# A change to a kernel

A Trainium2 kernel in Tile. Each change is traced through the code before it is run; then its result is given, and at the end why.

## The inputs

From the reference program:

~~~python
kernel_name = 'mk_conv_seq_d2_conv_nhwc256_a2aab9'
def setup_inputs(seed: int = 0):
    np.random.seed(seed)
    _w = jnp.asarray
    def _rec_inputs():
        import jax
        import jax.numpy as jnp
        _gk = jax.random.key(seed)
        x = -0.0002928 + 1 * jax.random.normal(jax.random.fold_in(_gk, 1), (4, 64, 64, 256), jnp.float32)
        return x
    x = _rec_inputs()
    def _L0_conv_setup():
        import jax, jax.numpy as jnp
        import numpy as np
        C = 256
        CQK = C // 8
        key = jax.random.key(seed)
        ks = jax.random.split(key, 8)
        B, H, W = (4, 64, 64)
        inputs = jax.random.normal(ks[0], (B, H, W, C), dtype=jnp.float32)
        s = 1.0 / np.sqrt(C)
        Wq = jax.random.normal(ks[1], (C, CQK), dtype=jnp.float32) * s
        bq = jnp.zeros((CQK,), dtype=jnp.float32)
        Wk = jax.random.normal(ks[2], (C, CQK), dtype=jnp.float32) * s
        bk = jnp.zeros((CQK,), dtype=jnp.float32)
        Wv = jax.random.normal(ks[3], (C, C), dtype=jnp.float32) * s
        bv = jnp.zeros((C,), dtype=jnp.float32)
        gamma = jnp.float32(0.7)
        return {'inputs': inputs, 'Wq': Wq, 'bq': bq, 'Wk': Wk, 'bk': bk, 'Wv': Wv, 'bv': bv, 'gamma': gamma}
    _L0_conv_all = _L0_conv_setup()
    _L0_conv_in = {k: v for k, v in _L0_conv_all.items() if k in ('Wq', 'bq', 'Wk', 'bk', 'Wv', 'bv', 'gamma', )}
    del _L0_conv_all
    def _L1_conv_setup():
        import jax, jax.numpy as jnp
        import numpy as np
        B, H, W, C = (4, 64, 64, 256)
        CQK, CV = (C // 8, C // 2)
        key = jax.random.key(seed)
        ks = jax.random.split(key, 5)
        s = lambda cin: 1.0 / np.sqrt(cin)
        return {'x': jax.random.normal(ks[0], (B, H, W, C), jnp.float32), 'Wf': jax.random.normal(ks[1], (C, CQK), jnp.float32) * s(C), 'bf': jnp.zeros((CQK,), jnp.float32), 'Wg': jax.random.normal(ks[2], (C, CQK), jnp.float32) * s(C), 'bg': jnp.zeros((CQK,), jnp.float32), 'Wh': jax.random.normal(ks[3], (C, CV), jnp.float32) * s(C), 'bh': jnp.zeros((CV,), jnp.float32), 'Wo': jax.random.normal(ks[4], (CV, C), jnp.float32) * s(CV), 'bo': jnp.zeros((C,), jnp.float32)}
    _L1_conv_all = _L1_conv_setup()
    _L1_conv_in = {k: v for k, v in _L1_conv_all.items() if k in ('Wf', 'bf', 'Wg', 'bg', 'Wh', 'bh', 'Wo', 'bo', )}
    del _L1_conv_all
    return {
        "x": x,
        "L0_conv_Wq": _L0_conv_in["Wq"],
        "L0_conv_bq": _L0_conv_in["bq"],
        "L0_conv_Wk": _L0_conv_in["Wk"],
        "L0_conv_bk": _L0_conv_in["bk"],
        "L0_conv_Wv": _L0_conv_in["Wv"],
        "L0_conv_bv": _L0_conv_in["bv"],
        "L0_conv_gamma": _L0_conv_in["gamma"],
        "L1_conv_Wf": _L1_conv_in["Wf"],
        "L1_conv_bf": _L1_conv_in["bf"],
        "L1_conv_Wg": _L1_conv_in["Wg"],
        "L1_conv_bg": _L1_conv_in["bg"],
        "L1_conv_Wh": _L1_conv_in["Wh"],
        "L1_conv_bh": _L1_conv_in["bh"],
        "L1_conv_Wo": _L1_conv_in["Wo"],
        "L1_conv_bo": _L1_conv_in["bo"],
    }
~~~

## The kernel

This version passes the check below. Parts that the changes do not touch are left out, as marked.

~~~python
from contextlib import ExitStack
import concourse.bass as bass
import concourse.tile as tile
from concourse import mybir
from concourse.masks import make_identity
from concourse._compat import with_exitstack
F32 = mybir.dt.float32
F32R = mybir.dt.float32r
I32 = mybir.dt.int32
AF = mybir.ActivationFunctionType
ALU = mybir.AluOpType
AX = mybir.AxisListType
P = 128
QB = 512
QB0 = 256
NT = QB // P
S = 32
DOWN = 2.0**-13
EPS = 2.0**-12
UP = 2.0**12
AHEAD = 3
OUT_AT = "5a 6b 11a 12b 13b 14b"
FIRST_OUT_AT = "2a 3a 5a 5b 5b 6b"
LATE_OUT_AT = "9b 10b 12b"
MOVED_AT = 1
KEEP, AHEAD_OF = 3, 1.0
Q_AHEAD = 6
VALUES_FROM = {7: 7 * 16 + 5, 6: 6 * 16 + 9}
VALUES_AT = [(0, ())] + [(2 * j - 2, (3, 7)) for j in range(1, 6)] + [(10, (1, 5, 9)), (13, (1, 5, 9))]
WIDE = 8
MANUAL_FROM = 8
SEEN_FROM, SEEN_EVERY = 17, 6
SPLIT1 = (0, 2, 4, 6, 8, 10, 12, 14)
MOVED_LAST = (2, 3, 4, 5, 6, 7, 8)
WHOLE_LAST = (12, 14)
MOVED_IMAGE = (2, 3, 5, 6, 8, 9, 11, 12)
MOVED_SUMS = (3, 5, 7, 9, 11, 14)
SUM_MIN, SUM_MAX, VALUE_MAX, GAMMA_MAX = 2.0**-64, 2.0**96, 2.0**16, 2.0**14
def general_path(tc, x, w0, w1, wo, bo, gamma, out):
    nc = tc.nc
    B, N, C = x.shape
    NCC, NB, NI = C // P, N // QB, N // (2 * P)
    D = w0[0].shape[1]
    CV = (w0[4].shape[1], w1[4].shape[1])
    with ExitStack() as ctx:
        const = ctx.enter_context(tc.tile_pool(name="g_const", bufs=1))
        data = ctx.enter_context(tc.tile_pool(name="g_data", bufs=1))
        work = ctx.enter_context(tc.tile_pool(name="g_work", bufs=2))
        ps_st = ctx.enter_context(tc.tile_pool(name="g_ps_st", bufs=2, space=bass.MemoryType.PSUM))
        ps_acc = ctx.enter_context(tc.tile_pool(name="g_ps_acc", bufs=1, space=bass.MemoryType.PSUM))
        ps_side = ctx.enter_context(tc.tile_pool(name="g_ps_side", bufs=2, space=bass.MemoryType.PSUM))
        ident = const.tile([P, P], F32, name="g_ident")
        make_identity(nc, ident)
        ones = const.tile([P, P], F32, name="g_ones")
        nc.vector.memset(ones, 1.0)
        sel = const.tile([P, P], F32, name="g_sel")
        nc.vector.memset(sel, 0.0)
# ... lines 58 to 60 left out
        for l, (q_w, q_b, k_w, k_b, v_w, v_b) in enumerate((w0, w1)):
# ... lines 62 to 64 left out
            ):
                w_sb = const.tile([P, NCC, P], F32, name=f"g_w{what}{l}")
                nc.vector.memset(w_sb, 0.0)
                b_sb = const.tile([P, 1], F32, name=f"g_b{what}{l}")
                nc.vector.memset(b_sb, 0.0)
                for g in (0, 64):
                    nc.vector.memset(b_sb[g + D : g + D + 1, :], extra)
                    nc.sync.dma_start(w_sb[:, :, g : g + D], w_dram.rearrange("(c p) d -> p c d", p=P))
                    nc.sync.dma_start(b_sb[g : g + D, :], b_dram.rearrange("(d o) -> d o", o=1))
                w_list.append(w_sb)
                b_list.append(b_sb)
            v_sb = const.tile([P, NCC, CV[l]], F32, name=f"g_wv{l}")
            nc.sync.dma_start(v_sb, v_w.rearrange("(c p) d -> p c d", p=P))
            wv.append(v_sb)
            vb_sb = const.tile([P, CV[l]], F32, name=f"g_bv{l}")
            nc.sync.dma_start(vb_sb, v_b.partition_broadcast(P))
            bv.append(vb_sb)
        wo_sb = const.tile([P, C], F32, name="g_wo")
        nc.sync.dma_start(wo_sb, wo)
        bo_sb = const.tile([P, C], F32, name="g_bo")
        nc.sync.dma_start(bo_sb, bo.partition_broadcast(P))
        gamma_sb = const.tile([P, 1], F32, name="g_gamma")
        nc.sync.dma_start(gamma_sb, gamma.partition_broadcast(P))
        def side_psum(name):
            return ps_side.tile([P, QB], F32, tag="g_side", name=name)
        with tc.For_i(0, B, 1, name="g_images") as b:
            xT = []
            for j in range(NB):
                x_nat = work.tile([P, NT, C], F32, tag="g_x_nat", name=f"g_x_nat_{j}")
                src = x[bass.ds(b, 1), j * QB : (j + 1) * QB, :].rearrange("b (t p) c -> p (b t) c", p=P)
                nc.sync.dma_start(x_nat, src)
                xT.append(data.tile([P, NCC, QB], F32, tag="g_xT", bufs=NB, name=f"g_xT_{j}"))
                for c in range(NCC):
                    ps = side_psum(f"g_psx_{j}_{c}")
                    for t in range(NT):
                        nc.tensor.transpose(ps[:, t * P : (t + 1) * P], x_nat[:, t, c * P : (c + 1) * P], ident)
                    nc.vector.tensor_copy(xT[j][:, c, :], ps)
            for l in range(2):
                q_t, k_t, v_t = [], [], []
                for j in range(NB):
                    for dst, w_sb, b_sb, what in ((q_t, wq[l], bq[l], "q"), (k_t, wk[l], bk[l], "k")):
                        dst.append(data.tile([P, QB], F32, tag=f"g_{what}", bufs=NB, name=f"g_{what}_{l}_{j}"))
                        ps = side_psum(f"g_ps{what}_{l}_{j}")
                        for c in range(NCC):
                            nc.tensor.matmul(ps, w_sb[:, c, :], xT[j][:, c, :], start=(c == 0), stop=(c == NCC - 1))
                        nc.scalar.activation(dst[j], ps, AF.Identity, bias=b_sb)
                    v_t.append(data.tile([P, NT, CV[l]], F32, tag=f"g_v{l}", bufs=NB, name=f"g_v_{l}_{j}"))
                    for t in range(NT):
                        ps = side_psum(f"g_psv_{l}_{j}_{t}")[:, : CV[l]]
                        for c in range(NCC):
                            tok = slice(t * P, (t + 1) * P)
                            nc.tensor.matmul(
                                ps, xT[j][:, c, tok], wv[l][:, c, :], start=(c == 0), stop=(c == NCC - 1)
                            )
                        nc.vector.tensor_add(v_t[j][:, t, :], ps, bv[l])
                for j in range(NB):
                    m8 = work.tile([P, NT, NB], F32, tag="g_m8", name=f"g_m8_{l}_{j}")
                    diag = work.tile([P, NT, P], F32, tag="g_diag", name=f"g_diag_{l}_{j}")
                    for t in range(NT):
# ... lines 124 to 130 left out
                        m = work.tile([P, 1], F32, tag="g_m", name=f"g_m_{l}_{j}_{t}")
# ... lines 132 to 136 left out
                    acc = ps_acc.tile([P, NCC, QB], F32, tag="g_acc", name=f"g_acc_{l}_{j}")
                    p_sum = work.tile([P, 2, QB], F32, tag="g_p_sum", name=f"g_p_sum_{l}_{j}")
                    for i in range(NI):
                        st = ps_st.tile([P, 2, QB], F32, tag="g_st", name=f"g_st_{l}_{j}_{i}")
# ... lines 141 to 147 left out
                        p = work.tile([P, 2, QB], F32, tag="g_p", name=f"g_p_{l}_{j}_{i}")
# ... lines 149 to 166 left out
                    r = work.tile([P, QB], F32, tag="g_r", name=f"g_r_{l}_{j}")
                    nc.vector.reciprocal(r, ps)
                    o_sb = work.tile([P, NCC, QB], F32, tag="g_o", name=f"g_o_{l}_{j}")
# ... lines 170 to 175 left out
                    y = work.tile([P, NT, C], F32, tag="g_y", name=f"g_y_{j}")
# ... lines 177 to 188 left out
def fast_path(ctx: ExitStack, tc: tile.TileContext, x, w0, w1, wo, bo, gamma, out, off):
    nc = tc.nc
    B, N, C = x.shape
    NCC = C // P
    NB = N // QB
    D = w0[0].shape[1]
    CV = (w0[4].shape[1], w1[4].shape[1])
    W = C + 2
    ROW = C + 4
    assert C == 2 * P and CV == (C, P) and D == 32 and N % QB == 0
    G = (4, 2)
    NQ = (N // QB0, N // QB)
    NI = (N // (G[0] * P), N // (G[1] * P))
    NS = QB0 // P
    NH = N // QB0
    split = [[l == 0 or i in SPLIT1 for i in range(NI[l])] for l in range(2)]
    V1 = NI[1] - sum(split[1])
    PER_LAYER = NQ[0] * NI[0]
    PER_IMAGE = 2 * PER_LAYER
    assert NQ[1] * NI[1] == PER_LAYER
    const = ctx.enter_context(tc.tile_pool(name="const", bufs=1))
    data = ctx.enter_context(tc.tile_pool(name="data", bufs=1))
    work = ctx.enter_context(tc.tile_pool(name="work", bufs=2))
    dram = ctx.enter_context(tc.tile_pool(name="dram", bufs=1, space=bass.MemoryType.DRAM))
    ps_main = ctx.enter_context(tc.tile_pool(name="ps_main", bufs=1, space=bass.MemoryType.PSUM))
    ps_side = ctx.enter_context(tc.tile_pool(name="ps_side", bufs=2, space=bass.MemoryType.PSUM))
    turned = {}
    def load_squares(key, tokens):
        t = work.tile([P, NCC, QB0], F32, tag="squares", bufs=2, name="squares_" + "_".join(map(str, key)))
        for c in range(NCC):
            for a in range(P // S):
                ch = c * P + a * S
                nc.sync.dma_start(
                    t[a * S : (a + 1) * S, c, :].rearrange("j (b i) -> j b i", i=S),
                    tokens[:, ch : ch + S].rearrange("(b j) i -> j b i", j=S),
                )
        turned[key] = t
    def load_half(b, h):
        if b < B and h < NH:
            load_squares((b, 0, h), x[b, h * QB0 : (h + 1) * QB0, :])
    rows = {}
    LEAD_BUFS = sum(split[1])
    LEAD = V1 // NS
    def load_first(h):
        if h < NH:
            tiles = []
            for n in range(h * NS, (h + 1) * NS):
                tiles.append(data.tile([P, C], F32, tag="v1", bufs=V1, name=f"x_nat_{n}"))
                nc.sync.dma_start(tiles[-1], x[0, n * P : (n + 1) * P, :])
            rows[0, 0, h] = (tiles, ident)
    ident = work.tile([P, NT, QB0], F32, tag="moved", bufs=1, name="ident")[:, 0, :P]
# ... lines 240 to 242 left out
    ident_dram = dram.tile([P, P], F32, name="ident_dram")
    nc.sync.dma_start(ident_dram, ident)
    ones = const.tile([P, 1], F32, name="ones")
    nc.vector.memset(ones, 1.0)
    quarters = const.tile([P, NT], F32, name="quarters")
# ... lines 248 to 250 left out
    inverse = const.tile([P, 2, N // P], F32, name="inverse")
    seen_v = const.tile([P, 2, NH], F32, name="seen_v")
    down = const.tile([P, 1], F32, name="down")
# ... lines 254 to 256 left out
    bv1 = const.tile([P, 1], F32, name="bv1")
    gamma_sb = const.tile([P, 1], F32, name="gamma")
    wo_sb = const.tile([P, C], F32, name="wo")
    for l, (q_w, q_b, k_w, k_b, v_w, v_b) in enumerate((w0, w1)):
        queue = (nc.scalar, nc.gpsimd)[l]
        w_sb = work.tile([P, NCC, 2 * D], F32, tag="small", bufs=4, name=f"wqk_whole{l}")
        b_sb = const.tile([P, 1], F32, name=f"bqk{l}")
# ... lines 264 to 266 left out
        w_parts = const.tile([P, NCC, 4 * D], F32R, name=f"wqk{l}")
# ... lines 268 to 272 left out
        v_sb = const.tile([P, NCC, CV[l]], F32, name=f"wv{l}")
# ... lines 274 to 278 left out
    def side_psum(name):
        return ps_side.tile([P, QB], F32, tag="side", name=name)
    v0 = []
    for j in range(NB):
        forms = {}
        for what, col in (("h", 1.0), ("l", 0.0), ("d", -EPS)):
            t = const.tile([P, NT, ROW], F32R, tag=f"v0{what}_{j}", name=f"v0{what}_{j}")
# ... lines 286 to 289 left out
    bias = dram.tile([2, C], F32, name="bias")
    def bias_unit():
        rows = work.tile([P, C], F32, tag="small", bufs=4, name="bias_v")
# ... lines 293 to 295 left out
        wide_bias = work.tile([P, P], F32, tag="small", bufs=4, name="wide_bias")
        nc.vector.memset(wide_bias, 1.0)
        nc.vector.tensor_scalar(wide_bias, wide_bias, bv1, None, ALU.mult)
        ps = side_psum("ps_bias")[:, :C]
        nc.tensor.matmul(ps, wide_bias, wo_sb, start=True, stop=True)
        rows = work.tile([P, C], F32, tag="small", bufs=4, name="bias_o")
# ... lines 302 to 306 left out
    q_t, moved_sums, first_p, later_sums, v_whole = {}, {}, [], [], {}
    todo = {}
    now = [-1]
    def put(n, slot, *stages):
        todo.setdefault((n, slot), []).extend(stages)
    def lead_psum(key, name, tag):
        if key < (0, 0, 2 * AHEAD):
            return ps_main.tile([P, QB], F32, tag=tag, name=name)
        return side_psum(name)
    def transpose_stages(b, l, h):
        key = (b, l, h)
        lead = b == l == 0 and h % 2 == 1
        def turn():
            tag = "v1_parts" if lead else "xT"
            xT[key] = data.tile([P, NCC, QB0], F32, tag=tag, bufs=LEAD_BUFS if lead else 1, name=f"xT_{b}_{l}_{h}")
# ... lines 322 to 332 left out
        def cut():
            x_parts[key] = [
                (data if lead else work).tile(
                    [P, NCC, QB0],
                    F32R,
                    tag="v1_parts" if lead else "squares",
                    bufs=LEAD_BUFS if lead else 2,
                    name=f"x{what}_{b}_{l}_{h}",
                )
                for what in "hl"
            ]
            nc.scalar.copy(x_parts[key][0], xT[key])
        def rest():
            nc.vector.tensor_sub(x_parts[key][1], xT[key], x_parts[key][0].bitcast(F32))
            if b == l == 0:
                load_first(h + LEAD)
        return turn, cut, rest
    def qk_stages(b, l, h):
        key = (b, l, h)
# ... lines 352 to 356 left out
        def multiply():
            t["ps"] = side_psum(f"psqk_{b}_{l}_{h}")[:, :QB0]
            for c in range(NCC):
                for n in range(2):
                    nc.tensor.matmul(
                        t["ps"],
                        wqk[l][:, c, :],
                        x_parts[key][n][:, c, :],
                        start=(c == n == 0),
                        stop=(c == NCC - 1 and n == 1),
                    )
        def take():
            t["parts"] = data.tile(
                [P, QB0],
                F32R,
                tag="v1_parts" if lead else "qk_parts",
                bufs=LEAD_BUFS if lead else 1,
                name=f"qk_parts_{b}_{l}_{h}",
            )
            nc.scalar.copy(t["parts"][bottom, :].bitcast(F32), t["ps"][top, :])
        def add():
            whole = t["parts"][bottom, :].bitcast(F32)
            nc.vector.scalar_tensor_tensor(whole, t["ps"][bottom, :], bqk[l][bottom, :], whole, ALU.add, ALU.add)
        def cut():
            nc.scalar.copy(t["parts"][top, :], t["parts"][bottom, :].bitcast(F32))
        def rest():
            parts = t["parts"]
            nc.vector.tensor_sub(parts[bottom, :], parts[bottom, :].bitcast(F32), parts[top, :].bitcast(F32))
            if part == 0:
                qk_dram[b, l, j] = dram.tile([2, 2, D, QB], F32, name=f"qk_dram_{b}_{l}_{j}")
# ... lines 387 to 389 left out
            if b == l == 0:
                near = parts.rearrange("(h w d) n -> h w d n", h=2, w=2)
                load_k(b, l, j, cols, near)
                if h == 0:
                    load_q(b, l, j, cols, near)
        return multiply, take, add, cut, rest
    def v_stages(b, l, h):
        key = (b, l, h)
# ... lines 398 to 400 left out
        def multiply():
            t["ps"] = ps = lead_psum(key, f"psv_{b}_{l}_{h}", "pair")[:, : NS * CV[l]].rearrange("p (t c) -> p t c", c=CV[l])
            for n in range(NS):
                for c in range(NCC):
                    nc.tensor.matmul(
                        ps[:, n, :],
                        xT[key][:, c, n * P : (n + 1) * P],
                        wv[l][:, c, :],
                        start=(c == 0),
                        stop=(c == NCC - 1),
                    )
        def look(high, seen):
            ps = side_psum(f"look_{b}_{h}").rearrange("p (t c) -> p t c", c=C)
            nc.scalar.activation(ps, high.bitcast(F32), AF.Abs, accum_out=seen)
        def take():
            ps = t["ps"]
            seen = seen_v[:, l, h : h + 1]
            if cut_v:
                if l == 0:
                    tiles = slice(part * NS, (part + 1) * NS)
                    t["forms"] = [v0[j][what][:, tiles, :C] for what in ("h", "l", "d")]
                else:
                    v = data.tile([P, 3 * NS, P], F32R, tag="v1_parts", bufs=sum(split[1]), name=f"v_{b}_{h}")
                    t["forms"] = [v[:, n * NS : (n + 1) * NS, :] for n in range(3)]
                    v_t[b, h] = dict(zip("hld", t["forms"]))
                if b == B - 1 and h in WHOLE_LAST and l == 1:
                    v_whole[h] = (
                        const.tile([P, G[1], P], F32, tag=kept_whole, name=f"v_whole_{h}")
                        if h == NH - 2
                        else work.tile([P, G[1], P], F32, tag="moved", bufs=1, name=f"v_whole_{h}")
                    )
                    nc.scalar.copy(v_whole[h], ps)
                nc.scalar.activation(t["forms"][0], ps, AF.Copy, scale=1.0 - DOWN)
                if b == l == 0:
                    put(SEEN_FROM + SEEN_EVERY * h, "b", lambda: look(t["forms"][0], seen))
                else:
                    nc.scalar.activation(t["forms"][1], ps, AF.Abs, accum_out=seen)
            else:
                v_t[b, h] = data.tile([P, G[1], P], F32, tag="v1", bufs=V1, name=f"v_{b}_{h}")
                nc.scalar.copy(v_t[b, h], ps)
                nc.scalar.activation(ps, ps, AF.Abs, accum_out=seen)
        def rest():
            if cut_v:
                high, low, d = t["forms"]
                nc.vector.scalar_tensor_tensor(d, high.bitcast(F32), -1.0 - EPS, t["ps"], ALU.mult, ALU.add)
                nc.vector.scalar_tensor_tensor(low, d.bitcast(F32), UP, high.bitcast(F32), ALU.mult, ALU.add)
        return multiply, take, rest
    def project_stages(b, l, h):
        return transpose_stages(b, l, h), qk_stages(b, l, h), v_stages(b, l, h)
    def load_rows(dst, parts, which, order):
        for n, h in enumerate(order):
            nc.gpsimd.dma_start(dst[n * D : (n + 1) * D, :], parts[h, which])
    def load_q(b, l, j, cols=slice(0, QB), parts=None):
        if (b, l, j) not in q_t:
            q_t[b, l, j] = data.tile([P, QB], F32R, tag="q", bufs=2, name=f"q_{b}_{l}_{j}")
        parts = qk_dram[b, l, j].bitcast(F32R) if parts is None else parts
        load_rows(q_t[b, l, j][:, cols], parts, 0, (0, 0, 1, 1))
    def load_k(b, l, j, cols=slice(0, QB), parts=None):
        if (b, l, j) not in k_t:
            k_t[b, l, j] = data.tile([P, QB], F32R, tag="k", bufs=NB, name=f"k_{b}_{l}_{j}")
        parts = qk_dram[b, l, j].bitcast(F32R) if parts is None else parts
        load_rows(k_t[b, l, j][:, cols], parts, 1, (0, 1, 0, 1))
    def nothing():
        pass
    moved_until, in_slot = [0.0, 0.0], {}
    last_block = B * PER_IMAGE - NI[1]
    free_at = {n: -1.0 for n in range(WIDE)}
    free_at.update({(j, what): -1.0 for j in (NB - 2, NB - 1) for what in "hld"})
# ... lines 469 to 471 left out
    def wide(name, until, dtype=F32):
        step = now[0] % PER_IMAGE - PER_LAYER
        until_step = until - (now[0] - now[0] % PER_IMAGE) - PER_LAYER
        def may_have(k):
            if isinstance(k, int):
                return True
            if isinstance(k, str):
                return step >= 0 and now[0] // PER_IMAGE == B - 1
            if dtype != F32R or step < 0:
                return False
            return now[0] // PER_IMAGE == B - 1 or until_step < VALUES_FROM[k[0]]
        which = min((k for k in free_at if may_have(k)), key=free_at.get)
        free_at[which] = until
        while any(held is not None and held == in_slot.get(which) for _, _, _, held in later_sums):
            later_sums.pop(0)[2]()
        in_slot[which] = name
        if isinstance(which, str):
            return const.tile([P, NT, QB0], dtype, tag=which, name=name)
        if not isinstance(which, int):
            return v0[which[0]][which[1]][:, :, :C]
        return work.tile([P, NT, QB0], dtype, tag=f"wide{which}", bufs=1, name=name)
    def small(name):
        return work.tile([P, C], F32, tag="small", bufs=4, name=name)
    class Step:
        def __init__(self, b, l, j, i):
            self.n = b * PER_IMAGE + l * PER_LAYER + j * NI[l] + i
            self.b, self.l, self.j, self.i = b, l, j, i
            self.first, self.last = i == 0, i == NI[l] - 1
            self.split = split[l][i]
            self.of_last = self.n >= last_block
            if self.of_last and i in WHOLE_LAST:
                self.split = False
            self.late = b == B - 1 and l == 1
            self.moved = MOVED_LAST if self.of_last else MOVED_IMAGE if self.late else MOVED_SUMS
            self.key = f"{b}_{l}_{j}_{i}"
        def scores(self):
            b, l, j, i = self.b, self.l, self.j, self.i
            n = 2 * QB // G[l]
            q0 = j * n % QB
            index = j * NI[1] + i
            in_pair = index > 0 and index % 2 == 0 if l == 1 else b > 0 and j == i == 0
            tag = "pair" if in_pair else "st"
            st = ps_main.tile([P, G[l], n], F32, tag=tag, name=f"st_{self.key}")
            for g in range(G[l]):
                kt = G[l] * i + g
                nc.tensor.matmul(
                    st[:, g, :],
                    k_t[b, l, kt // NT][:, kt % NT * P : (kt % NT + 1) * P],
                    q_t[b, l, j * n // QB][:, q0 : q0 + n],
                    start=True,
                    stop=True,
                )
            s_flat = st.rearrange("p g n -> p (g n)").rearrange("p (a n) -> p a n", n=QB0)
            if self.split:
                self.high = wide(f"high_{self.key}", self.n + 0.6, F32R)
                nc.scalar.activation(self.high, s_flat, AF.Exp, bias=down)
            kept = self.n - 0.3 if l == 0 else self.n + 1.8
            if l == 1 and i in self.moved:
                a = self.moved.index(i) % 2 if self.late else 0
                moved_until[a] = max(moved_until[a], self.n - 0.4) + 2.3
                kept = max(kept, moved_until[a])
            self.p = wide(f"p_{self.key}", kept)
            nc.scalar.activation(self.p, s_flat, AF.Exp)
        def move_sum(self):
            b, j, i = self.b, self.j, self.i
            if self.l == 1 and i in self.moved:
                order, both = self.moved.index(i), 1 + self.late
                if order < both:
                    tag = accumulators[2 * (j % 2) + order] if self.late else "moved"
                    pool = const if self.late else work
                    moved_sums[b, j, order] = pool.tile(
                        [P, NT, QB0], F32, tag=tag, bufs=1, name=f"p_sum_moved_{b}_{j}_{order}"
                    )
                    nc.gpsimd.dma_start(moved_sums[b, j, order], self.p)
                else:
                    nc.gpsimd.dma_start(moved_sums[b, j, order % both], self.p, accum_op=ALU.add)
                if both == 2 and i == self.moved[-1]:
                    nc.gpsimd.dma_start(moved_sums[b, j, 0], moved_sums[b, j, 1], accum_op=ALU.add)
        def cut_low(self):
            if self.split:
                self.low = wide(f"low_{self.key}", self.n + 0.7, F32R)
                nc.vector.tensor_sub(self.low, self.p, self.high.bitcast(F32))
        def cut_both(self):
            if self.split:
                self.d = wide(f"d_{self.key}", self.n + (1.0 if self.l == 0 else 1.9), F32R)
                nc.vector.scalar_tensor_tensor(
                    self.d, self.low.bitcast(F32), -UP, self.high.bitcast(F32), ALU.mult, ALU.add
                )
        def add_up(self, p_sum):
            if self.l == 0 or self.i in self.moved:
                return
            kept = [i for i in range(NI[1]) if i not in self.moved]
            if self.i == kept[0]:
                first_p.append(self.p)
                return
            def issue():
                other = first_p.pop(0) if self.i == kept[1] else p_sum
                nc.vector.tensor_add(p_sum, other, self.p)
            later_sums.append((1.15, self.n + (KEEP if self.n < last_block else 0), issue, f"p_{self.key}"))
        def products_first(self, acc, s, what):
            p, v, which = {
# ... lines 573 to 575 left out
            for g in range(G[0]):
                nc.tensor.matmul(
                    acc[2 * s + which][:, :width],
                    p[:, g, s * P : (s + 1) * P],
# ... lines 580 to 582 left out
                )
        def products_second(self, acc, parts, halves=(slice(0, QB // QB0),), between=None):
            v = v_t[self.b, self.i]
            if self.of_last and self.i in v_whole:
                v = v_whole[self.i]
            last_split = max(i for i in SPLIT1 if not (self.of_last and i in WHOLE_LAST))
            for part in parts:
                p, v_part, which, first, last = {
                    "h": lambda: (self.high, v["h"], 0, self.i == SPLIT1[0], False),
                    "l": lambda: (self.low, v["l"], 0, False, self.i == last_split),
                    "d": lambda: (self.d, v["d"], 1, False, False),
                    "whole": lambda: (self.p, v, 1, self.i == 1, self.last),
                }[part]()
                for cols in halves:
                    if between and cols is not halves[0]:
                        between()
                    for g in range(G[1]):
                        nc.tensor.matmul(
                            acc[which].rearrange("p (a n) -> p a n", n=QB0)[:, cols, :],
                            v_part[:, g, :],
# ... lines 603 to 606 left out
    def out_rows(b, j, s):
        row = j * QB0 + s * P
        return out[b, row : row + P, :]
    def take_first(b, j, acc, o, s):
        o.append(work.tile([P, W], F32, tag="o", name=f"o_{b}_{j}_{s}"))
        nc.scalar.activation(o[s], acc[2 * s][:, :W], AF.Copy, scale=1.0 + EPS)
    def end_first(b, j, acc, o, n_next):
# ... lines 614 to 616 left out
        jj, part = divmod(j, QB // QB0)
        x_old = x_res.pop((b, j))
        def residual(s):
            def issue():
                n = j * NS + s
                g = work.tile([P, 1], F32, tag="g", name=f"g_{key}_{s}")
                nc.vector.reciprocal(inverse[:, 0, n : n + 1], o[s][:, C : C + 1])
                nc.vector.tensor_mul(g, inverse[:, 0, n : n + 1], gamma_sb)
                x_new = small(f"x1_{key}_{s}")
                if j == NQ[0] - 1:
                    if s == 0:
                        rows[b, 1, NH - 1] = ([], idents.pop(b))
                    rows[b, 1, NH - 1][0].append(x_new)
                nc.vector.scalar_tensor_tensor(x_new, o[s][:, :C], g, x_old[s], ALU.mult, ALU.add)
                if part == 0 and s == 0:
                    x1_dram[b, jj] = dram.tile([QB, C], F32, name=f"x1_dram_{b}_{jj}")
                row = part * QB0 + s * P
                if j < NQ[0] - 1:
                    nc.sync.dma_start(x1_dram[b, jj][row : row + P, :], x_new)
                nc.gpsimd.dma_start(out_rows(b, j, s), x_new, accum_op=ALU.add)
            return issue
        if j < NQ[0] - 1:
            put(n_next + 1, "b", residual(0))
            put(n_next + 2, "b", residual(1))
        else:
            put(n_next, "a", residual(0))
            put(n_next, "b", residual(1))
    def take_first_two(b, j, acc):
        o = []
        for h in range(QB // QB0):
            o.append(work.tile([P, W], F32, tag="o", name=f"o_{b}_{j}_{h}"))
            nc.scalar.activation(o[h][:, :QB0], acc[0][:, h * QB0 : (h + 1) * QB0], AF.Copy, scale=1.0 + EPS)
        return o
    def end_second(b, j, acc, p_sum, o, n_next):
        key = f"{b}_{j}"
        sums = [None]
        def add_moved():
            nc.vector.tensor_add(p_sum, p_sum, moved_sums[b, j, 0])
        def fold():
            sums[0] = data.tile([P, QB], F32, tag="xT", bufs=1, name=f"sums_{key}")
            nc.vector.tensor_add(sums[0].rearrange("p (a n) -> p a n", n=QB0), p_sum[:, :NS, :], p_sum[:, NS:, :])
        wait = j < NQ[1] - 1
        if not wait:
            while later_sums:
                later_sums.pop(0)[2]()
        for h in range(QB // QB0):
            nc.vector.tensor_add(o[h][:, :QB0], o[h][:, :QB0], acc[1][:, h * QB0 : (h + 1) * QB0])
        held = {}
        def store():
            held["dram"] = dram.tile([P, QB], F32, name=f"sums_dram_{key}")
            nc.sync.dma_start(held["dram"], sums[0])
        def gather():
            held["rows"] = data.tile([P, NT, P], F32, tag="xT", bufs=1, name=f"rows_{key}")
            for t in range(NT):
                part = held["dram"][:, t * P : (t + 1) * P].rearrange("(g r) q -> r g q", r=S)
                nc.sync.dma_start(held["rows"][t * S : (t + 1) * S, :, :], part)
        def add_rows():
            rows = held["rows"]
            nc.vector.tensor_add(rows[:, : NT // 2, :], rows[:, : NT // 2, :], rows[:, NT // 2 :, :])
            nc.vector.tensor_add(rows[:, 0, :], rows[:, 0, :], rows[:, 1, :])
        n = j * NT
        def count():
            held["ps"] = ps = side_psum(f"ps_sums_{key}")
            if "rows" in held:
                nc.tensor.matmul(ps[:, :NT], held["rows"][:, 0, :], quarters, start=True, stop=True)
                return
            for t in range(NT):
                nc.tensor.matmul(
                    ps[:, t : t + 1], sums[0][:, t * P : (t + 1) * P], ones[:, :1], start=True, stop=True
                )
        def divide():
            nc.vector.reciprocal(inverse[:, 1, n : n + NT], held["ps"][:, :NT])
        def output(h):
            def multiply():
                held[h] = ps = side_psum(f"pso_{key}_{h}").rearrange("p (s c) -> p s c", c=C)
                for s in range(NS):
                    nc.tensor.matmul(ps[:, s, :], o[h][:, s * P : (s + 1) * P], wo_sb, start=True, stop=True)
            def give():
                for s in range(NS):
                    t = h * NS + s
                    y = small(f"y_{key}_{t}")
                    nc.scalar.activation(y, held[h][:, s, :], AF.Copy, scale=inverse[:, 1, n + t : n + t + 1])
                    row = j * QB + t * P
                    nc.gpsimd.dma_start(out[b, row : row + P, :], y, accum_op=ALU.add)
            return multiply, give
        out_at = OUT_AT if wait and b < B - 1 else LATE_OUT_AT if wait else FIRST_OUT_AT
        if wait:
            put(n_next + MOVED_AT, "b", lambda: later_sums.append((1.15, n_next + 3, add_moved, None)))
            put(n_next + MOVED_AT, "b", lambda: later_sums.append((0.6, n_next + 4, fold, f"p_sum_{b}_{j}")))
        else:
            put(n_next, "b", add_moved)
            put(n_next + 1, "b", fold)
        out_at = out_at.split()
        put_all(n_next, " ".join(out_at[:-3]), (store, gather, add_rows))
        count_at, *outputs_at = [int(at[:-1]) for at in out_at[-3:]]
        put(n_next + count_at, "b", count)
        put(n_next + count_at + 1, "a", divide)
        for h, at in enumerate(outputs_at):
            multiply, give = output(h)
            put(n_next + at, "b", multiply)
            put(n_next + at + 1, "b", give)
    ending = {}
    def load_last_rows():
        ending["x"] = []
        for h in range(QB // QB0):
            t = work.tile([P, NS, C], F32, tag="squares", bufs=2, name=f"x_last_{h}")
            row = N - QB + h * QB0
            nc.sync.dma_start(t, out[B - 1, row : row + QB0, :].rearrange("(s p) c -> p s c", p=P))
            ending["x"] += [t[:, n, :] for n in range(NS)]
    def last_sums(p_sum):
        for p in (steps[-2].p, moved_sums[B - 1, NQ[1] - 1, 0], steps[-1].p):
            nc.vector.tensor_add(p_sum, p_sum, p)
        ending["sums"] = sums = data.tile([P, QB], F32, tag="xT", bufs=1, name="sums_last")
        nc.vector.tensor_add(sums.rearrange("p (a n) -> p a n", n=QB0), p_sum[:, :NS, :], p_sum[:, NS:, :])
    def last_denominators():
        ps = side_psum("ps_last")
        for t in range(NT):
            nc.tensor.matmul(
                ps[:, t : t + 1], ending["sums"][:, t * P : (t + 1) * P], ones[:, :1], start=True, stop=True
            )
        nc.vector.reciprocal(inverse[:, 1, -NT:], ps[:, :NT])
        in_range(inverse[:, 1, -NT:])
        nc.vector.tensor_scalar(low, size, 1.0, None, ALU.is_lt)
    def count_off():
        count = side_psum("count")[:1, :1]
        nc.tensor.matmul(count, ones, low, start=True, stop=True)
        nc.scalar.copy(off, count)
    def last_outputs(acc, o):
        halves = range(QB // QB0)
        ps = [ps_main.tile([P, 2, QB], F32, tag=("st", "pair")[h], name=f"pso_last_{h}") for h in halves]
        count_off()
        for h in halves:
            nc.vector.tensor_add(o[h][:, :QB0], o[h][:, :QB0], acc[1][:, h * QB0 : (h + 1) * QB0])
            for s in range(NS):
                nc.tensor.matmul(ps[h][:, s, :C], o[h][:, s * P : (s + 1) * P], wo_sb, start=True, stop=True)
        for t in range(NT):
            n = N // P - NT + t
            h, s = divmod(t, NS)
            y = ending["x"][t]
            nc.vector.scalar_tensor_tensor(y, ps[h][:, s, :C], inverse[:, 1, n : n + 1], y, ALU.mult, ALU.add)
            row = N - QB + t * P
            (nc.sync, nc.scalar)[h].dma_start(out[B - 1, row : row + P, :], y)
    def run(stages):
        for u in stages:
            u()
# ... lines 762 to 768 left out
    where = {(s.b, s.l, s.j, s.i): n for n, s in enumerate(steps)}
    def put_all(n, at, stages):
        for where, stage in zip(at.split(), stages):
            put(n + int(where[:-1]), where[-1], stage)
    def put_half(n, b, h, at):
        (turn, cut, rest), qk, v = project_stages(b, 1, h)
        load = nothing if h == NH - 1 else lambda: load_squares((b, 1, h), x1_rows(b, h))
        put_all(n, at, (load, turn, cut, rest, qk[0], qk[1], qk[2], qk[3], qk[4], v[0], v[1], v[2]))
    def put_next(n, b, h, at):
        (turn, cut, rest), qk, v = project_stages(b, 0, h)
        def keep():
            turn()
            xT_dram[b, h] = dram.tile([P, NCC, QB0], F32, name=f"xT_dram_{b}_{h}")
            nc.sync.dma_start(xT_dram[b, h], xT[b, 0, h])
        load = lambda: load_half(b, h)
        put_all(n, at, (load, keep, cut, rest, qk[0], qk[1], qk[2], qk[3], qk[4]))
    def put_values(m, b, h):
        v = v_stages(b, 0, h)
        def fetch():
            xT[b, 0, h] = work.tile([P, NCC, QB0], F32, tag="squares", bufs=2, name=f"xT_again_{b}_{h}")
            nc.sync.dma_start(xT[b, 0, h], xT_dram[b, h])
        put(m - 3, "a", fetch)
        put(m, "b", v[0])
        put(m + 1, "a", v[1])
        put(m + 1, "b", v[2])
    idents = {}
    def load_ident(b):
        idents[b] = work.tile([P, P], F32, tag="ident", bufs=1, name=f"ident_{b}")
        nc.sync.dma_start(idents[b], ident_dram)
    def plan(n, b, l, j):
        if l == 0 and j == NQ[0] // 2:
            put(n, "b", lambda: load_ident(b))
        if l == 0 and j >= 1:
            put_half(n, b, j - 1, "3b 5b 5b 6b 7b 8a 8b 8b 9b 8b 9a 11b")
# ... lines 803 to 814 left out
    def x1_rows(b, h):
        jj, part = divmod(h, QB // QB0)
        return x1_dram[b, jj][part * QB0 : (part + 1) * QB0, :]
    steps[0].scores()
    steps[1].scores()
# ... lines 820 to 822 left out
    keys = [(b, l, j) for b in range(B) for l in range(2) for j in range(NB)][NB:]
    acc, p_sum, o = None, None, []
    tensor_clock, vector_clock = 0.0, 0.0
    put(1, "b", bias_unit)
    size = const.tile([P, 1], F32, name="size")
    low = const.tile([P, 1], F32, name="low")
    def in_range(sums_inverse):
        n = sums_inverse.shape[-1]
        good = small("good")[:, :n]
        nc.vector.tensor_scalar(good, sums_inverse, 1.0 / SUM_MAX, None, ALU.is_ge)
        nc.vector.scalar_tensor_tensor(good, sums_inverse, 1.0 / SUM_MIN, good, ALU.is_le, ALU.mult)
        nc.vector.tensor_reduce(low, good, AX.X, ALU.min)
        nc.vector.tensor_mul(size, size, low)
    def sizes():
        nc.vector.tensor_mul(size, gamma_sb, gamma_sb)
        nc.vector.tensor_scalar(size, size, GAMMA_MAX**2, None, ALU.is_le)
    def seen_values(l):
        good = small("good")[:, :NH]
        nc.vector.tensor_scalar(good, seen_v[:, l, :], VALUE_MAX, None, ALU.is_le)
        nc.vector.tensor_reduce(low, good, AX.X, ALU.min)
        nc.vector.tensor_mul(size, size, low)
    put(PER_LAYER - 14, "b", sizes)
    for b in range(B):
        put(b * PER_IMAGE + PER_LAYER - 12, "b", lambda: seen_values(0))
        put(b * PER_IMAGE + PER_LAYER + 5, "b", lambda: in_range(inverse[:, 0, :]))
        put(b * PER_IMAGE + PER_LAYER + NI[1] + 6, "b", lambda: seen_values(1))
        if b < B - 1:
            put((b + 1) * PER_IMAGE + NI[0] + 2, "b", lambda: in_range(inverse[:, 1, :]))
    put(last_block + 12, "b", lambda: in_range(inverse[:, 1, :-NT]))
    put(last_block + 10, "b", load_last_rows)
    for n, s in enumerate(steps):
        if s.first:
            plan(n, s.b, s.l, s.j)
    ordered = ExitStack()
    for n, s in enumerate(steps):
        now[0] = n
        b, l, j = s.b, s.l, s.j
        if n == last_block:
            tc.mark_branch_hint_location("in_range", "LikelyTaken", mybir.ALL_ENGINES)
        if n == MANUAL_FROM:
            ordered.enter_context(tc.manual_schedule())
        if s.first:
            o = []
            acc = [ps_main.tile([P, QB], F32, tag=f"acc{a}", name=f"acc{a}_{b}_{l}_{j}") for a in range(2)]
            if l == 0:
                pair = ps_main.tile([P, 2, QB], F32, tag="pair", name=f"acc_pair_{b}_{j}")
                acc += [pair[:, a, :] for a in range(2)]
            if l == 1:
                p_sum = wide(f"p_sum_{b}_{j}", n + NI[1] + MOVED_AT + 2.5)
        if l == 0 and s.i == NI[0] - 3:
            x_res[b, j] = []
            for t in range(NS):
                x_res[b, j].append(small(f"x_res_{b}_{j}_{t}"))
                row = (j * NS + t) * P
                nc.sync.dma_start(x_res[b, j][t], x[b, row : row + P, :])
                nc.sync.dma_start(out_rows(b, j, t), bias[1, :].partition_broadcast(P))
        if l == 0 and s.i == NI[0] - 2:
            for t in range(NS):
                nc.gpsimd.dma_start(x_res[b, j][t], bias[0, :].partition_broadcast(P), accum_op=ALU.add)
        ahead = steps[n + Q_AHEAD] if n + Q_AHEAD < len(steps) else None
        if ahead is not None and ahead.first:
            k = (ahead.b, ahead.l, ahead.j * (QB0, QB)[ahead.l] // QB)
            if k not in q_t:
# ... lines 886 to 888 left out
        after, later = (steps[n + k] if n + k < len(steps) else beyond for k in (1, 2))
        early = []
        if b == l == j == 0 and s.i + AHEAD < NB:
            early = [project_stages(0, 0, 2 * (s.i + AHEAD) + k) for k in range(2)]
            run([u for x in early for u in x[0]])
        run(todo.pop((n, "a"), []))
        s.move_sum()
        if l == 0:
            s.cut_both()
            after.cut_low()
        else:
# ... lines 900 to 905 left out
            if n < len(steps) - 2:
                s.add_up(p_sum)
        if l == 1:
            if n == len(steps) - 2:
                while later_sums:
                    later_sums.pop(0)[2]()
                last_sums(p_sum)
            if s.last:
                o = take_first_two(b, j, acc)
            if s.first and j == 0:
                s.products_second(acc, ("h", "l"))
            later.scores()
            run(todo.pop((n, "b"), []))
            while later_sums and (later_sums[0][1] <= n or vector_clock + later_sums[0][0] <= tensor_clock + AHEAD_OF):
                took, _, issue, _ = later_sums.pop(0)
                issue()
                vector_clock += took
            behind = steps[n - 1] if not s.first and steps[n - 1].split else None
            if s.last and behind:
                behind.products_second(acc, ("d",))
            if n == len(steps) - 1:
                halves = [slice(k, k + 1) for k in range(QB // QB0)]
                s.products_second(acc, ("whole",), halves, last_denominators)
            elif not (s.first and j == 0):
                s.products_second(acc, ("h", "l") if s.split else ("whole",))
            if not s.last and behind:
                behind.products_second(acc, ("d",))
            if n == len(steps) - 1:
                last_outputs(acc, o)
            elif s.last:
                vector_clock += 0.8
                end_second(b, j, acc, p_sum, o, n + 1)
        else:
            for half, what in ((0, "h"), (0, "l"), (1, "h"), (1, "l")) if s.first or s.last else ((0, "h"), (1, "h"), (0, "l"), (1, "l")):
# ... lines 940 to 956 left out
def tile_two_attention_layers(tc: tile.TileContext, *args):
    nc = tc.nc
    with tc.tile_pool(name="flag", bufs=1) as pool:
        off = pool.tile([1, 1], I32, name="off")
        fast_path(tc, *args, off)
        flag = nc.values_load(off[0:1, 0:1], min_val=0, max_val=4 * P, skip_runtime_bounds_check_because="a count")
        with tc.If(flag < 1, preferred_fallthrough_block=False, label="in_range") as usual:
            pass
        with usual.Else():
            general_path(tc, *args)
_INS = [
# ... lines 968 to 971 left out
def kernel(**inputs):
# ... lines 973 to 977 left out
    for name in _INS:
# ... lines 979 to 982 left out
        a[name] = nc.dram_tensor(f"in_{name}", v.shape, mybir.dt.from_np(v.dtype), kind="ExternalInput").ap()
    shape = inputs["x"].shape
    out = nc.dram_tensor("out", shape, F32, kind="ExternalOutput").ap()
# ... lines 986 to 1001 left out
~~~

## The check

Each version is built for the chip and then run in the instruction-level simulator with its race detector on. The run must end, and the outputs must be finite and agree with the reference within bounds. A version can fail by a data race, a semaphore race, a deadlock, NaN or inf, wrong values, a read of memory that it has not written, or a refusal by the build. The simulator fills memory that was never written with NaN and refuses most reads of bytes that still belong to an earlier tile. Tile gives a tile its slot at its first write; tiles of one tag take their slots in the order in which the code first writes them, while other ready work may be reordered; a deadlock over slots is found when the kernel is built.

## Change 1, to the kernel above

~~~diff
--- before.py
+++ after.py
@@ -30,7 +30,7 @@
 WIDE = 8
 MANUAL_FROM = 8
 SEEN_FROM, SEEN_EVERY = 17, 6
-SPLIT1 = (0, 2, 4, 6, 8, 10, 12, 14)
+SPLIT1 = (0, 2, 3, 5, 7, 9, 11, 12, 14)
 MOVED_LAST = (2, 3, 4, 5, 6, 7, 8)
 WHOLE_LAST = (12, 14)
 MOVED_IMAGE = (2, 3, 5, 6, 8, 9, 11, 12)
@@ -652,6 +652,10 @@
         sums = [None]
         def add_moved():
             nc.vector.tensor_add(p_sum, p_sum, moved_sums[b, j, 0])
+        def join_moved():
+            while any(held == f"p_sum_{b}_{j}" for _, _, _, held in later_sums):
+                later_sums.pop(0)[2]()
+            nc.gpsimd.dma_start(p_sum, moved_sums[b, j, 0], accum_op=ALU.add)
         def fold():
             sums[0] = data.tile([P, QB], F32, tag="xT", bufs=1, name=f"sums_{key}")
             nc.vector.tensor_add(sums[0].rearrange("p (a n) -> p a n", n=QB0), p_sum[:, :NS, :], p_sum[:, NS:, :])
@@ -701,7 +705,10 @@
             return multiply, give
         out_at = OUT_AT if wait and b < B - 1 else LATE_OUT_AT if wait else FIRST_OUT_AT
         if wait:
-            put(n_next + MOVED_AT, "b", lambda: later_sums.append((1.15, n_next + 3, add_moved, None)))
+            if b == B - 1:
+                put(n_next + MOVED_AT, "b", lambda: later_sums.append((1.15, n_next + 3, add_moved, None)))
+            else:
+                put(n_next + 2, "a", join_moved)
             put(n_next + MOVED_AT, "b", lambda: later_sums.append((0.6, n_next + 4, fold, f"p_sum_{b}_{j}")))
         else:
             put(n_next, "b", add_moved)
~~~

### Trace

1. Hunks in order.
   - `SPLIT1` goes from 8 entries to 9: odd 3, 5, 7, 9, 11 replace 4, 6, 8, 10, and 0, 2, 12, 14 stay. This touches `split[1]`, `V1` (8 to 7), `LEAD_BUFS` (8 to 9), `LEAD` (4 to 3), tags `v1`, `v1_parts` and `wide0..7`, and the flags in `products_second`.
   - `join_moved` is new: it drains `later_sums`, then issues an accumulating gpsimd DMA from `moved_sums` into `p_sum`.
   - For `b < B - 1` it replaces the queued `add_moved`, at slot `n_next + 2`, "a". The `fold` line is unchanged.

2. Do the PSUM flags survive? N = 4096, so NI[1] = 16. Step 0 is split and opens acc[0]. Step 1 is whole and opens acc[1] before step 0's "d" is added. Step 15 is whole and ends acc[1]. `last_split` is 14, or 11 in the last block, and both are real splits. 12 and 14 remain split, so `v_whole` is still created under `cut_v`. The flags hold.

3. Pools: `v1_parts` gains one 3 KiB slot and `v1` loses one 1 KiB slot, +2 KiB per partition. The total cannot be formed from the printed lines. `load_first` runs LEAD = 3 halves ahead, 6 tiles in 7 slots, which fits.

4. Is the new DMA legal? `p_sum` and `moved_sums` are both F32 [P, NT, QB0] in SBUF. The Trainium skill ties accumulation during DMA to the GpSimd queue, which is used here.

5. Does `join_moved` run before `fold`? `fold` enters `later_sums` at `n_next + 1`, "b", with held name `p_sum_{b}_{j}`. At `n_next + 2`, "a", the loop `while any(held == f"p_sum_{b}_{j}" ...)` pops until that entry is gone, so it issues `fold` itself. If `fold` was popped earlier, it was also first. The DMA then adds the moved terms to `p_sum` after `sums[0]` was formed. Six of 16 key steps (3, 5, 7, 9, 11, 14) would be missing from the denominators of images 0 to 2, j = 0 to 6. The values would be finite and wrong, if the kernel builds.

6. Do wide slots still suffice? `wide` takes the key with the least `free_at`. With `b < B - 1`, string tags are barred, and v0 slots need `until_step < VALUES_FROM`, at most 117. In j = 7 (layer steps 112 to 127) from about i = 5 only `wide0..7` remain. Times below are i values within j = 7. Lifetimes: high n+0.6, low n+0.7, d n+1.9, unmoved p n+1.8. Moved p by the 2.3 recurrence: 3 to 4.9, 5 to 7.2, 7 to 9.5, 9 to 11.8, 11 to 14.1.

7. The old pattern at step 12: p10 11.8, d10 11.9, p11 14.1, p12 13.8, p13 14.8, p_sum, high12 12.6, low12 12.7. All eight are held, and d12 takes p10's slot, already past. The old count just fits.

8. The new pattern. After step 9: p9 11.8, p10 11.8, p11 14.1, high11 11.6, p_sum, low9 9.7, p8 9.8, d9 10.9.
   - Step 10: low11 takes low9's slot; `later.scores()` gives high12 p8's slot and p12 d9's slot.
   - Step 11 begins with p9 11.8, p10 11.8, p11 14.1, p12 13.8, p_sum, high11 11.6, low11 11.7, high12 12.6.
   - The minimum is high11.

9. What is allocated next? Lines 900 to 905, the layer-1 cut order, are left out. The lifetimes place d of step n within step n: high is expected free at n+0.6 although `cut_both` reads `self.high`, and d is used at n+1.
   - If `d_11` comes first, it takes high11's slot (`bufs=1`) while its only instruction reads `self.high`. Its write needs the release of high11, and that release needs this same instruction.
   - If `low_12` comes first, VectorE waits on high11, whose reader `d_11` is behind it on VectorE under `manual_schedule`.
   - Either order is a cycle.

10. Does the drain in `wide` help? It pops `later_sums` only for a held name equal to the slot's occupant; `high_...` is never a held name. The min rule also ignores p9 and p10, at 11.8, in favour of 11.6. Nothing printed breaks the cycle.

11. Elsewhere: earlier blocks still have v0 slots (14 keys, or 11 late in j = 6), so the 2, 3 pair has room; the last image gains string tags. The cycle belongs to images 0 to 2 at j = 7, where 11 and 12 are adjacent splits.

12. Ranking: the slot cycle appears while the kernel is built, ahead of any numbers. The fold order from step 5 would give wrong values if the hidden cut order avoided the cycle. The forecast is a deadlock over the wide slots, with wrong values as the alternative.

Verdict before the run: it deadlocks (chance of passing: 3 in 100).

### Result

The version deadlocked.

~~~text
DeadlockException: Deadlock detected!
Tile d_0_1_7_11_9294 (needed by I-9295, InstTensorScalarPtr from kernel.py::557) is waiting for a slot of tag 'wide3' of pool 'work' (bufs=1); all of that tag's slots are held by high_0_1_7_11_9250.
Tile high_0_1_7_14_9317 (needed by I-9318, InstActivation from kernel.py::527) is waiting for a slot of tag 'wide6' of pool 'work' (bufs=1); all of that tag's slots are held by high_0_1_7_12_9280.
Tile k_1_0_7_9346 (needed by I-9347, InstDMACopy from kernel.py::452) is waiting for a slot of tag 'k' of pool 'data' (bufs=8); all of that tag's slots are held by k_0_1_7_7311, k_1_0_0_9081, k_1_0_1_9106, k_1_0_2_9147, k_1_0_3_9185, k_1_0_4_9227, k_1_0_5_9263, k_1_0_6_9307.
If the tiles on a line above must be live at the same time, raise bufs= for their tag or give some of them another tag.
  line 995, in kernel: with tile.TileContext(nc) as tc:
~~~

## Trying a fix

Steps 8 and 9 found it: `d_0_1_7_11` waits for `wide3`, held by its own input `high_0_1_7_11`. The late split pair 11, 12 must become an early one. Step 5's misplaced fold, hidden behind this, needs `join_moved` before the fold is queued.

~~~diff
--- before.py
+++ after.py
@@ -31,5 +31,5 @@
 MANUAL_FROM = 8
 SEEN_FROM, SEEN_EVERY = 17, 6
-SPLIT1 = (0, 2, 3, 5, 7, 9, 11, 12, 14)
+SPLIT1 = (0, 2, 3, 4, 6, 8, 10, 12, 14)
 MOVED_LAST = (2, 3, 4, 5, 6, 7, 8)
 WHOLE_LAST = (12, 14)
@@ -709,5 +709,5 @@
                 put(n_next + MOVED_AT, "b", lambda: later_sums.append((1.15, n_next + 3, add_moved, None)))
             else:
-                put(n_next + 2, "a", join_moved)
+                put(n_next + MOVED_AT, "b", join_moved)
             put(n_next + MOVED_AT, "b", lambda: later_sums.append((0.6, n_next + 4, fold, f"p_sum_{b}_{j}")))
         else:
~~~

Nine splits remain. Steps 2 to 4 can borrow the `v0` slots of j = 7 for tiles that end before 117; `d_4` then finds `low_3` at 3.7, and from step 6 the count is the original one. The accumulate now precedes every fold. Risks are the added 2 KiB per partition, with little room left by a rough total, a sum still queued when its slot is reused early, and the left-out cut order. Chance of passing: 66 in 100.

The patched version passed the check.

The run confirms that the patched version builds and gives right values in the simulator; it was not run on a chip. It cures the slot cycle, and the earlier join cures the fold order, though neither hunk was tested alone. It gives up the odd split steps 5, 7, 9 and 11. "must become an early one": dropping step 11 would also part the pair. "precedes every fold": only where `join_moved` is used. `wide` still has no guard.

## Why change 1 failed

The deciding rule comes from the code: `wide` takes the least `free_at` and never compares it with the current step, so a booking such as `self.n + 0.6` is only a rank. With `bufs=1`, an output given its own input's slot waits for itself. Before the change, some slot was always booked earlier than the input. The second rule is that moved sums must be in `p_sum` before `fold` reads it; `add_moved`, queued ahead of `fold`, ensured that.

On a chip. The build stops while the instructions are being ordered, so no program exists and nothing reaches a chip.

The trace in hindsight. Step 9 decided it, on the slot table of step 8. The recurrence and the eight bookings recount correctly. Step 7 names p10's slot for d12, but p9 and p10 are both booked to 11.8 and p13 takes one of the two first, so the name is not settled there; the count of eight is.

Step 9 rested on the left-out layer-1 cut order and gave two branches; the message shows the first. The low12-first branch is not run. Step 11's spread to images 1 and 2 is not run either; the message shows the `wide` cycle in image 0 only. Step 3 left the space total open; the patched version keeps nine splits, so the same pool sizes, and it builds.

Step 5's second fault is real in the code: `join_moved` pops `fold` before adding the moved sums. No run shows it alone. The patched version calls `join_moved` before `fold` is queued, so its loop finds nothing to pop.

To carry over. When a change alters which steps take slots from a hand-booked pool with one buffer per tag, replay the slot choice at the tightest block and check that no output is given the slot of a tile that its own instruction, or a later one on the same engine, still has to read. When it moves an addition, check that it still comes before the read of the sum.
